# A change to a kernel

A Trainium2 kernel in raw Bass. Each change is traced through the code before it is run; then its result is given, and at the end why.

## The inputs

From the reference program:

~~~python
kernel_name = 'mk_decoder_postln_d2_seqx_r4_977c6f'
~~~

The reference program's inputs, by name, type and shape:

~~~text
x: float32 [8, 256, 512]
ctx_1024: float32 [8, 256, 256]
fside_BxSx2_0: float32 [8, 256, 2]
mask_BxS2_bf1: bool [8, 256]
L0_attn_Wq: float32 [512, 2048]
L0_attn_Wk: float32 [512, 512]
L0_attn_Wv: float32 [512, 512]
L0_attn_Wo: float32 [2048, 512]
L0_xattn_Wq: float32 [512, 2048]
L0_xattn_Wk: float32 [256, 1024]
L0_xattn_Wv: float32 [256, 1024]
L0_xattn_Wo: float32 [2048, 512]
L0_ffn_gate_w: float32 [8, 512]
L0_ffn_W: float32 [512, 512]
L0_ffn_atoms: float32 [64, 4096]
L0_ffn_expert_atom_weights: float32 [8, 64]
L0_ffn_importance: float32 [8, 4096]
L0_ffn_mask_idx: int32 [4096]
L1_attn_Wq: float32 [512, 512]
L1_attn_Wk: float32 [512, 128]
L1_attn_Wv: float32 [512, 128]
L1_attn_Wo: float32 [512, 512]
L1_xattn_Wq: float32 [512, 512]
L1_xattn_Wkv: float32 [256, 1024]
L1_xattn_Wout: float32 [512, 512]
L1_xattn_bout: float32 [512]
L1_ffn_SU_ug: float32 [512]
L1_ffn_SU_dp: float32 [2048]
L1_ffn_Wscale_ug: float32 [4096]
L1_ffn_Wscale_dp: float32 [512]
L1_ffn_W_up: float32 [2048, 512]
L1_ffn_W_gate: float32 [2048, 512]
L1_ffn_W_down: float32 [512, 2048]
~~~

## The kernel

This version passes the check below. Parts that the changes do not touch are left out, as marked.

~~~python
import numpy as np
import concourse.bass as bass
from concourse import mybir
# ... lines 4 to 9 stand in the diff
AX = mybir.AxisListType
P = 128
BATCH, SEQ, DIM = 8, 256, 512
TILES = SEQ // P
NTILE = BATCH * TILES
DC = DIM // P
# ... lines 16 to 21 stand in the diff
C_ID, C_OWN, C_BAND, C_CAUSAL, C_HAD, C_NHAD, C_COS, C_SIN, C_FREQ, C_RANK, C_BEFORE, C_SPARE, C_OWN_T, C_SLOT = (
    0, 128, 256, 512, 768, 896, 1024, 1056, 1088, 1096, 1112, 1240, 1241, 1369)
C_COLS = C_SLOT + 2 * NTILE + EXPERTS
def constants():
# ... lines 26 to 39 left out
    half = 8
# ... lines 41 to 54 left out
class Chip:
    def __init__(self, nc, ctx):
        sb = lambda name, shape, dt=FP32: ctx.enter_context(nc.sbuf_tensor(name, shape, dt))
        self.nc = nc
        self.x = sb("x_all", [P, NTILE + TILES, DIM])
# ... lines 60 to 70 stand in the diff
    def __init__(self, buf, size):
        self.buf, self.size, self.at = buf, size, 0
    def __call__(self, *shape):
        n = int(np.prod(shape))
        flat = self.buf[:, self.at:self.at + n]
        self.at += n
        assert self.at <= self.size, self.at
        names = "abcd"[:len(shape)]
        if len(shape) == 1:
            return flat
        return flat.rearrange(f"p ({' '.join(names)}) -> p {' '.join(names)}",
                              **{n_: s for n_, s in zip(names, shape)})
def clear_semaphores(nc, semaphores):
    with nc.Block() as block:
        @block.sync
        def _(sp):
            for sem in semaphores:
                sp.sem_clear(sem)
def ln_vector(dve, chip, out_banks, batch, s, it):
    for t in range(TILES):
        last = dve.tensor_tensor(chip.res[:, t, :], out_banks[t][:, :],
                                 chip.x[:, bass.ds(batch * TILES + t, 1), :], ALU.add)
    last.then_inc(s["out_read"], 1)
# ... lines 94 to 100 left out
    for _ in range(3):
# ... lines 102 to 107 left out
def ln_rows(dve, chip, batch, s):
    for t in range(TILES):
        dve.bn_stats(chip.stat[:, t, 0:6], chip.res[:, t, :])
# ... lines 111 to 115 left out
    for t in range(TILES):
        last = dve.tensor_scalar(chip.x[:, bass.ds(batch * TILES + t, 1), :], chip.res[:, t, :],
                                 chip.stat[:, t, 6:7], chip.rstd[:, t:t + 1], ALU.subtract, ALU.mult)
    last.then_inc(s["x_ready"], 1)
# ... lines 120 to 143 stand in the diff
    KVW = groups * HD
    PAIRS = H // 2
    NK, NV = groups // 2, TILES * KVW // 512
    NJ = NK + NV + PAIRS + 2 + (2 if cross else 0)
    assert NJ % 2 == 0
# ... lines 149 to 163 stand in the diff
        ctx_sb, ctxT = carve(TILES, CTX_DIM), carve(CC, SEQ)
        mask8 = carve(BATCH * SEQ // 4).bitcast(mybir.dt.uint8)
        bias, maskcol8 = carve(SEQ), carve(BATCH * TILES // 4).bitcast(mybir.dt.uint8)
        maskcol = carve(BATCH * TILES)
        mc = carve(TILES)
    kv_src = ctxT if cross else chip.xT
    KEYS = [(0, 2), (0, 2)] if cross else [(0, 1), (0, 2)]
    COL = [0, 256]
    proj = chip.bank[0:2]
    score = chip.bank[2:4]
    trans = chip.bank[4]
    obank = chip.bank[5]
    out = chip.bank[6:8]
    with c:
# ... lines 178 to 185 stand in the diff
            if cross:
                sp.dma_start(ctx_sb, ctx_dram[0, :, :].rearrange("(t p) d -> p t d", p=P)).then_inc(s["ctx_loaded"], 16)
                sp.dma_start(mask8, mask_dram.rearrange("b s -> (b s)").partition_broadcast(P)).then_inc(s["mask_loaded"], 16)
                with nc.allow_non_contiguous_dma(reason="2048 mask bytes onto the partitions"):
# ... lines 190 to 201 stand in the diff
                for j in range(2):
                    for i in range(4):
                        cc, t = 2 * j + i // 2, i % 2
                        last = pe.transpose(proj[j][:, 128 * i:128 * i + 128],
                                            chip.xs[:, t, cc * P:(cc + 1) * P], chip.ident)
# ... lines 207 to 217 stand in the diff
                    pe.wait_ge(s["ctx_loaded"], it * 16 + 16)
                    for cc in range(CC):
# ... lines 220 to 222 left out
                        last.then_inc(s["proj_ready"], 1)
                    pe.drain().then_inc(s["ctx_used"], 1)
                pe.wait_ge(w.wk_loaded, 16)
                for n in range(NK):
                    b = bank()
                    if n == 0:
                        pe.wait_ge(s["proj_copied"], it * NJ + j + 1)
                    for i in range(2):
                        g = 2 * n + i
                        for cc in range(KC):
                            last = pe.matmul(b[:, i * SEQ:(i + 1) * SEQ], wk[:, cc, g * HD:(g + 1) * HD],
                                             kv_src[:, cc, :], start=(cc == 0), stop=(cc == KC - 1))
                    last.then_inc(s["proj_ready"], 1)
                pe.wait_ge(w.wv_loaded, 16)
                for n in range(NV):
                    b = bank()
                    t, col = n % TILES, n // TILES * 512
                    for cc in range(KC):
                        last = pe.matmul(b[:, :], kv_src[:, cc, t * P:(t + 1) * P], wv[:, cc, col:col + 512],
# ... lines 242 to 255 stand in the diff
                    if h >= 2:
                        pe.wait_ge(s["masked"], it * H + h - 1)
                    g = h * groups // H
# ... lines 259 to 263 left out
                def turn(h):
                    pe.wait_ge(s["probs_ready"], it * H + h + 1)
                    if h >= 1:
                        pe.wait_ge(s["probsT_copied"], it * H + h)
# ... lines 268 to 272 left out
                def values(h):
                    pe.wait_ge(s["probsT_copied"], it * H + h + 1)
                    if h >= 1:
                        pe.wait_ge(s["heads_copied"], it * H + h)
                    g = h * groups // H
                    for k in range(TILES):
                        q0 = 0 if cross else k * P
                        last = pe.matmul(obank[:, (h % 2) * SEQ + q0:(h % 2 + 1) * SEQ], v[:, k, g * HD:(g + 1) * HD],
                                         probsT[:, h % 2, k * SEQ + q0:(k + 1) * SEQ],
                                         start=(k == 0), stop=(k == TILES - 1), skip_group_check=True)
                    last.then_inc(s["heads_ready"], 1)
                def output(h0, h1):
                    if h0 == 0:
                        pe.wait_ge(w.wo_loaded, 16)
                    pe.wait_ge(s["heads_copied"], it * H + h1)
# ... lines 288 to 291 left out
                    if h1 == H:
                        last.then_inc(s["out_ready"], 1)
                for step in range(H + 5):
# ... lines 295 to 298 left out
                    if step == H:
                        pe.wait_ge(s["xs_ready"], it + 2)
                        pe.wait_ge(s["proj_copied"], it * NJ + NJ)
# ... lines 302 to 304 left out
                    if 4 <= step < H + 4:
                        turn(step - 4)
                    if step >= 5:
                        values(step - 5)
                    if step == H + 1:
# ... lines 310 to 323 stand in the diff
                    nonlocal j
                    act.wait_ge(s["proj_ready"], it * NJ + j + 3)
                    copy(dst, proj[j % 2][:, 0:cols]).then_inc(s["proj_copied"], 1)
                    j += 1
                if cross:
                    for cc in range(CC):
                        evacuate(ctxT[:, cc, :], SEQ)
                for n in range(NK):
                    evacuate(kT[:, 2 * n:2 * n + 2, :].rearrange("p g q -> p (g q)"))
                for n in range(NV):
                    t, col = n % TILES, n // TILES * 512
                    if cross:
                        if n == 0:
                            act.wait_ge(s["bias_ready"], it + 1)
                        act.wait_ge(s["proj_ready"], it * NJ + j + 3)
                        act.activation(v[:, t, col:col + 512], proj[j % 2][:, :], ACT.Copy, scale=mc[:, t:t + 1])\
                           .then_inc(s["proj_copied"], 1)
# ... lines 341 to 343 left out
                for step in range(H + 5):
                    if step < H and step % 2 == 0:
                        evacuate(qT[:, step // 2 % 2, :])
                    if 1 <= step <= H:
                        h = step - 1
                        act.wait_ge(s["masked"], it * H + h + 1)
# ... lines 350 to 353 left out
                        last.then_inc(s["exp_ready"], 1)
                    if step == H // 2:
# ... lines 356 to 368 stand in the diff
                dve.drain()
            with dve.Fori(0, BATCH) as it:
                if cross:
# ... lines 372 to 374 left out
                    dve.tensor_scalar(bias, bias, 1.0, -LOW, ALU.subtract, ALU.mult).then_inc(s["bias_ready"], 1)
                    dve.drain()
                for step in range(H + 4):
                    if step >= 4:
                        h = step - 4
                        dve.wait_ge(s["probsT_ready"], it * H + h + 1)
                        if cross:
                            dve.tensor_copy(probsT[:, h % 2, :], trans[:, :]).then_inc(s["probsT_copied"], 1)
                        else:
                            dve.tensor_copy(probsT[:, h % 2, 0:SEQ], trans[:, 0:SEQ])
                            dve.tensor_copy(probsT[:, h % 2, SEQ + P:], trans[:, SEQ + P:])\
                               .then_inc(s["probsT_copied"], 1)
                    if step < H:
                        h = step
                        dve.wait_ge(s["scores_ready"], it * H + h + 1)
# ... lines 390 to 403 left out
                    if 1 <= step <= H:
                        h = step - 1
                        dve.wait_ge(s["exp_ready"], it * H + h + 1)
                        dve.reciprocal(inv[:, h % SLOTS, :], den[:, h % SLOTS, :])
                        dve.drain()
                        for t, (k0, nk) in enumerate(KEYS):
# ... lines 410 to 425 stand in the diff
        self.products = nc.dram_tensor("expert_products", (SLOTS_OF_TOKENS * P, DIM), FP32).ap()
# ... lines 427 to 446 stand in the diff
                .then_inc(self.set_added, 16)
            pool.wait_ge(self.set_added, 16 * (i + 1))
def start(nc, chip, x_dram, const_dram, t, atoms_dram, mix_dram, importance_dram, index_dram, load_weights):
    c = ExitStack()
    big = c.enter_context(nc.sbuf_tensor("expert_big", [P, 12288], FP32))
    carve = Carve(c.enter_context(nc.sbuf_tensor("expert_work", [P, 4096], FP32)), 4096)
    zero = t.zero[:, :]
    atoms = big[0:ATOMS, 0:NSPARSE]
    importance = big[0:EXPERTS, 4096:4096 + NSPARSE]
    same = big[:, 8192:8192 + SETS * P].rearrange("p (i s) -> p i s", i=SETS)
# ... lines 457 to 461 left out
    before = carve(SETS)
# ... lines 463 to 466 left out
    with c:
        s = {n: c.enter_context(nc.semaphore(f"{n}_e")) for n in (
# ... lines 469 to 471 left out
        c.callback(clear_semaphores, nc, list(s.values()))
        block = c.enter_context(nc.Block())
        @block.sync
        def _(sp):
            sp.dma_start(index, index_dram.rearrange("(p i) -> p i", i=SETS)).then_inc(s["index_loaded"], 16)
            sp.dma_start(mix, mix_dram).then_inc(s["mix_loaded"], 16)
            sp.dma_start(chip.const[:, :], const_dram).then_inc(s["const_loaded"], 16)
            sp.dma_start(importance, importance_dram).then_inc(s["importance_loaded"], 16)
            sp.dma_start(atoms, atoms_dram).then_inc(s["atoms_loaded"], 16)
            sp.dma_start(chip.x[:, 0:NTILE, :], x_dram.rearrange("b (t p) d -> p (b t) d", p=P)).then_inc(s["x_loaded"], 16)
            load_weights(sp)
            sp.wait_ge(s["zeros_ready"], 1)
            t.clear(sp)
            sp.wait_ge(s["x_loaded"], 16)
# ... lines 486 to 517 left out
        def _(act):
            act.wait_ge(s["mix_max"], 1)
            act.activation(mix, mix, ACT.Exp, bias=mstat[:, 1:2], accum_out=mstat[:, 2:3]).then_inc(s["mix_exp"], 1)
            act.wait_ge(s["imp_ready"], 1)
            act.activation(flat(gate), chip.bank[1][:, 0:SETS * EXPERTS], ACT.Exp, scale=-1.0)\
               .then_inc(s["imp_exp"], 1)
# ... lines 524 to 576 left out
def experts(nc, chip, t, gate_dram, w_dram):
    DVE_TILES = 8
    UNROLL = 4
    c = ExitStack()
    chip.sequence_buffers(c, "m")
    weights = c.enter_context(nc.sbuf_tensor("weights_m", [P, 26624], FP32))
    WT = weights[:, 0:DC * DIM].rearrange("p (c r) -> p c r", c=DC)
    at = DC * DIM
# ... lines 585 to 588 left out
    carve = Carve(c.enter_context(nc.sbuf_tensor("work_m", [P, 11264], FP32)), 11264)
    xT, xs = [chip.xT, carve(DC, SEQ)], [chip.xs, carve(TILES, DIM)]
    stats = carve(NTILE, 8)
    rstd, newton, variance = (carve(NTILE) for _ in range(3))
    shared = carve(2 * UNROLL * DIM)
# ... lines 594 to 600 left out
    logit, low, key, one, two, sent, place, count = (carve(NTILE, EXPERTS) for _ in range(8))
    before = carve(NTILE + 1, EXPERTS)
# ... lines 603 to 609 left out
    slot_expert_int = carve(SLOTS_OF_TOKENS).bitcast(INT32)
    tick, ticks = carve(1), carve(2 * TILES)
    rank = chip.const[:, C_RANK:C_RANK + EXPERTS].unsqueeze(1).to_broadcast([P, NTILE, EXPERTS])
# ... lines 613 to 615 left out
    wide = lambda a: a.unsqueeze(2).to_broadcast([P, NTILE, EXPERTS])
    by_tile = lambda cols: cols.rearrange("p (t e) -> p t e", t=NTILE)
    ranks, counts = (by_tile(chip.bank[1][:, i * NTILE * EXPERTS:(i + 1) * NTILE * EXPERTS]) for i in range(2))
    with c:
# ... lines 620 to 630 stand in the diff
        def _(sp):
            sp.dma_start(gate_rows, gate_dram).then_inc(s["gate_loaded"], 16)
            sp.dma_start(w_rows, w_dram.rearrange("(c p) n -> p c n", p=P)).then_inc(s["w_loaded"], 16)
            for cc in range(DC):
                if cc >= 2:
                    sp.wait_ge(s["chunk_used"], cc - 1)
# ... lines 637 to 643 stand in the diff
            with sp.Fori(1, SLOTS_OF_TOKENS // UNROLL) as it:
                for k in range(UNROLL):
                    sp.wait_ge(s["slot_turned"], it * UNROLL + k + 1 - UNROLL)
                    sp.dma_start(slot_rows[:, k, :], t.rows[bass.ds(it * (UNROLL * P) + k * P, P), :]).then_inc(slot_loaded[k], 16)
            sp.wait_ge(s["x_ready"], 2)
        @block.tensor
        def _(pe):
            def transpose_pair(pair):
                for u in range(2):
                    pe.wait_ge(s["xs_ready"], 2 * pair + u + 1)
# ... lines 654 to 686 left out
            pe.matmul(counts, chip.const[:, C_HAD:C_HAD + 1].to_broadcast([P, P]), sent, start=True, stop=True)\
              .then_inc(s["ranks_ready"], 1)
            with pe.Fori(0, BATCH // 2) as it:
                transpose_pair(it + BATCH // 2)
                for u in range(2):
                    pe.wait_ge(s["xT_copied"], 4 * it + 2 * BATCH + 2 * u + 2)
                    for tile in range(TILES):
                        pe.wait_ge(s["dense_copied"], 4 * it + 2 * u + tile + 1)
# ... lines 695 to 728 left out
        def _(act):
            copy = lambda dst, src: act.activation(dst, src, ACT.Copy)
# ... lines 731 to 784 left out
        def _(dve):
# ... lines 786 to 849 left out
            dve.tensor_copy(dest_int, dest).then_inc(s["dest_ready"], 1)
# ... lines 851 to 866 left out
            with dve.Fori(0, BATCH) as it:
                dve.wait_ge(s["dense_copied"], it * TILES + TILES + 2)
                dve.memset(tick, 0.0)
                rows = total[:, bass.ds(it * TILES, TILES), :]
# ... lines 871 to 876 left out
            with dve.Fori(1, SLOTS_OF_TOKENS // UNROLL) as it:
                for k in range(UNROLL):
                    dve.wait_ge(s["slot_done"], it * UNROLL + k + 1)
                    dve.wait_ge(stored[k], 16 * it)
                    dve.tensor_copy(product[:, k, :], out[k % 2][:, :]).then_inc(s["product_copied"], 1)
            with dve.Fori(0, BATCH // 2) as it:
                for u in range(2):
                    n = 2 * it + u
                    dve.wait_ge(back[u], 64 * it + 64)
                    dve.memset(tick, 0.0)
                    rows = [total[:, bass.ds(n * TILES + tile, 1), :] for tile in range(TILES)]
# ... lines 888 to 902 left out
            for tile in range(DVE_TILES):
                last = dve.tensor_scalar(chip.x[:, tile, :], total[:, tile, :],
                                         stats[:, tile, 6:7], rstd[:, tile:tile + 1], ALU.subtract, ALU.mult)
            last.then_inc(s["x_ready"], 1)
        @block.gpsimd
        def _(pool):
            for cc in range(DC):
                pool.wait_ge(chunk_loaded[cc % 2], 16 * (cc // 2 + 1))
                pool.tensor_copy(M[:, cc, :, 0:DIM // 2], stage[:, cc % 2, :].rearrange("p (r e) -> p e r", e=EXPERTS)[:, :, 0:DIM // 2])\
                    .then_inc(s["chunk_used2"], 1)
            pool.wait_ge(s["dest_ready"], 1)
            place_of = lambda tile, i: bass.IndirectOffsetOnAxis(ap=dest_int[:, i, tile:tile + 1].bitcast(mybir.dt.uint32), axis=0)
# ... lines 915 to 921 stand in the diff
                    pool.dma_start(t.products[bass.ds(it * (UNROLL * P) + k * P, P), :], product[:, k, :]).then_inc(stored[k], 16)
            for k in range(UNROLL):
                pool.wait_ge(stored[k], 16 * (SLOTS_OF_TOKENS // UNROLL))
            for n in range(BATCH):
                if n >= 2:
                    pool.wait_ge(returned, n - 1)
                for tile in range(TILES):
# ... lines 929 to 935 stand in the diff
        assert len(first) % 2 == 0 and len(each) % 2 == 0
        self.first, self.each = first, each
        self.name = {n: j for j, (n, _) in enumerate(each)}
        self.name_first = {n: j for j, (n, _) in enumerate(first)}
    def count(self, uses, engine):
        return sum(e == engine for _, e in uses)
    def place(self, name, batch):
        if batch is None:
# ... lines 944 to 962 left out
def rotary_tables(nc, chip, keep, fside_dram):
    NT = NTILE + TILES
    chip.rot_sin, chip.rot_cos = (keep.enter_context(nc.sbuf_tensor(n, [P, NT, HW], FP32)) for n in ("rot_sin", "rot_cos"))
    with ExitStack() as c:
        sb = lambda name, shape: c.enter_context(nc.sbuf_tensor(name, shape, FP32))
        pos = sb("pos", [P, NT, 2])
        ang, turns, red = sb("ang", [P, NT, 8]), sb("turns", [P, NT, 8]), sb("red", [P, NT, 8])
        loaded, reduced, taken = (c.enter_context(nc.semaphore(n)) for n in ("pos_loaded", "ang_reduced", "sin_taken"))
        block = c.enter_context(nc.Block())
# ... lines 972 to 976 left out
        def _(sp):
            sp.wait_ge(reduced, 1)
            with nc.allow_non_contiguous_dma(reason="two positions a token"):
                sp.dma_start(pos[:, 0:NTILE, :], fside_dram.rearrange("b (t p) a -> p (b t) a", p=P)).then_inc(loaded, 16)
        @block.scalar
        def _(act):
            for i, table in enumerate((chip.rot_sin, chip.rot_cos)):
                act.wait_ge(reduced, i + 2)
                odd = table[:, :, :].rearrange("p n (f two) -> p n f two", two=2)[:, :, :, 1]
                act.activation(odd, red[:, :, :], ACT.Sin).then_inc(taken, 1)
# ... lines 987 to 1015 left out
def attention_narrow(nc, chip, wq_dram, wk_dram, wv_dram, wo_dram, ctx_dram=None, bias_dram=None,
                     fside_dram=None):
    cross = ctx_dram is not None
    tag = "y" if cross else "c"
    KC = CC if cross else DC
    KVH = NH if cross else 8
    KW = KVH * HW
# ... lines 1023 to 1029 left out
    sb = lambda name, shape, dt=FP32: c.enter_context(nc.sbuf_tensor(f"{name}_{tag}", shape, dt))
    wq, wo = sb("wq", [P, DC, DIM]), sb("wo", [P, DC, DIM])
    wk, wv = sb("wk", [P, KC, KW]), sb("wv", [P, KC, KW])
# ... lines 1033 to 1045 left out
        ctx_sb, ctxT = sb("ctx", [P, TILES, CTX_DIM]), sb("ctxT", [P, CC, SEQ])
# ... lines 1047 to 1068 left out
    with c:
# ... lines 1070 to 1074 left out
        block = c.enter_context(nc.Block())
# ... lines 1076 to 1078 left out
        def _(sp):
            sp.dma_start(wk[:, :, :], wk_dram.rearrange("(c p) n -> p c n", p=P)).then_inc(s["wk_loaded"], 16)
            sp.dma_start(wq[:, :, :], wq_dram.rearrange("(c p) n -> p c n", p=P)).then_inc(s["wq_loaded"], 16)
            sp.dma_start(wv[:, :, :], wv_dram.rearrange("(c p) n -> p c n", p=P)).then_inc(s["wv_loaded"], 16)
            if cross:
                sp.dma_start(ctx_sb[:, :, :], ctx_dram[0, :, :].rearrange("(t p) d -> p t d", p=P))\
                  .then_inc(s["ctx_loaded"], 16)
            sp.dma_start(wo[:, :, :], wo_dram.rearrange("(c p) n -> p c n", p=P)).then_inc(s["wo_loaded"], 16)
            if cross:
                sp.dma_start(bout[:, :], bias_dram.partition_broadcast(P)).then_inc(s["bias_loaded"], 16)
                with sp.Fori(1, BATCH) as it:
                    sp.wait_ge(s["ctx_used"], it)
                    sp.dma_start(ctx_sb[:, :, :], ctx_dram[bass.ds(it, 1), :, :].rearrange("b (t p) d -> p (b t) d", p=P))\
                      .then_inc(s["ctx_loaded"], 16)
                sp.wait_ge(s["ctx_used"], BATCH)
                sp.dma_start(ctx_sb[:, :, :], ctx_dram[0, :, :].rearrange("(t p) d -> p t d", p=P))\
                  .then_inc(s["ctx_loaded"], 16)
            sp.wait_ge(s["x_ready"], BATCH)
# ... lines 1097 to 1106 left out
        def _(pe):
# ... lines 1108 to 1115 left out
            def prepare(name, batch, par):
# ... lines 1117 to 1133 left out
                elif name[0] in "qkv" and name[1] != "T":
# ... lines 1135 to 1143 left out
                    w, src, chunks = {"q": (wq, chip.xT, DC), "k": (wk, kv_src, KC), "v": (wv, kv_src, KC)}[name[0]]
                    width = DIM if name[0] == "q" else KW
# ... lines 1146 to 1192 left out
            def values(h, batch, par):
                pe.wait_ge(s["exp_ready"], batch * NH + h + 1)
                if h % 8 == 0 and h >= 16:
                    pe.wait_ge(s["heads_copied"], batch * 4 + h // 8 - 1)
                r = VW * (h % 4)
                b = hbank[h // 8 % 2]
                col = h // 4 % 2 * SEQ
                kh = h if cross else h // 4
                for k in range(TILES):
                    q0 = 0 if cross else k * P
                    last = pe.matmul(b[r:r + VW, col + q0:col + SEQ], v[:, par, k, kh, :],
                                     probsT[:, h % PTS, k * SEQ + q0:(k + 1) * SEQ],
                                     start=(k == 0), stop=(k == TILES - 1), skip_group_check=True)
                last.then_inc(s["values_ready"], 1)
                if h % 8 == 7:
                    pe.drain().then_inc(s["heads_ready"], 1)
# ... lines 1209 to 1266 left out
        def _(act):
            copy = lambda dst, src: act.activation(dst, src, ACT.Copy)
# ... lines 1269 to 1325 left out
        def _(dve):
# ... lines 1327 to 1330 left out
            def rotate(name, batch, par):
# ... lines 1332 to 1336 left out
                width = heads_ * HW
# ... lines 1338 to 1356 left out
                if q:
                    d = parts[:, t, :, :].rearrange("p h (r l w) -> p l h r w", r=2, l=2)
                    hi, lo = [d[:, 0]], [d[:, 1]]
                elif cross:
                    d = parts[:, t, :, :].rearrange("p h (l r w) -> p l h r w", r=2, l=2)
                    hi, lo = [d[:, 0]], [d[:, 1]]
                else:
                    d = flat_parts[:, 0:KVH * P].rearrange("p (h c l r w) -> p l c h r w", c=2, r=2, l=2, w=HW)
                    hi, lo = [d[:, 0, 0], d[:, 0, 1]], [d[:, 1, 0], d[:, 1, 1]]
# ... lines 1366 to 1401 left out
            def negate():
                dve.drain()
                hi, lo = neg_hl[:, :, :, 0, :], neg_hl[:, :, :, 1, :]
# ... lines 1405 to 1470 left out
INTER = 2048
MC = INTER // P
BLOCK = 2
# ... lines 1474 to 1477 left out
def hadamard_inputs(nc, chip, y_hi, y_lo, down, sign_up_dram, down_dram, scale_down_dram):
    with ExitStack() as c:
        sb = lambda name, shape: c.enter_context(nc.sbuf_tensor(name, shape, FP32))
        rows = sb("down_rows", [P, DC, INTER])
        sign, scale = sb("sign_up", [P, DC]), sb("scale_down", [P, DC])
        half, folded = sb("half_turned", [P, DC, SEQ]), sb("folded", [P, DC, SEQ])
        chip.sequence_buffers(c, "h")
        xs, xT = chip.xs, chip.xT
# ... lines 1486 to 1491 left out
        block = c.enter_context(nc.Block())
        @block.sync
        def _(sp):
            with nc.allow_non_contiguous_dma(reason="512 signs and scales onto the partitions"):
                sp.dma_start(sign[:, :], sign_up_dram.rearrange("(c p) -> p c", p=P)).then_inc(s["small_loaded"], 16)
                sp.dma_start(scale[:, :], scale_down_dram.rearrange("(c p) -> p c", p=P)).then_inc(s["small_loaded"], 16)
            for o in range(DC):
                sp.dma_start(rows[:, o, :], down_dram[o * P:(o + 1) * P, :]).then_inc(rows_loaded[o], 16)
        @block.tensor
        def _(pe):
            for b in range(BATCH + 1):
                chunks = (2 * b, 2 * b + 1) if b < BATCH else ()
# ... lines 1504 to 1535 left out
        def _(act):
            copy = lambda dst, src, **k: act.activation(dst, src, ACT.Copy, **k)
# ... lines 1538 to 1565 left out
        def _(dve):
# ... lines 1567 to 1572 left out
            def butterfly(dst, src, first, w):
                lo, hi = src[:, first:first + w], src[:, first + w:first + 2 * w]
# ... lines 1575 to 1607 left out
def hadamard_ffn(nc, chip, sign_up_dram, sign_down_dram, scale_up_dram, scale_down_dram,
                 up_dram, gate_dram, down_dram):
    with ExitStack() as c:
        sb = lambda name, shape, dt=FP32: c.enter_context(nc.sbuf_tensor(name, shape, dt))
# ... lines 1612 to 1614 left out
        rows = sb("ug_rows", [P, BLOCK, 2, DIM])
# ... lines 1616 to 1626 left out
        block = c.enter_context(nc.Block())
# ... lines 1628 to 1630 left out
        def _(sp):
# ... lines 1632 to 1635 left out
            def load(blk):
                for kind, w in enumerate((gate_dram, up_dram)):
                    src = w[bass.ds(blk * (BLOCK * P), BLOCK * P), :].rearrange("(c p) n -> p c n", p=P)
                    sp.dma_start(rows[:, :, kind, :], src).then_inc(s["rows_loaded"], 16)
# ... lines 1640 to 1724 left out
        def _(dve):
# ... lines 1726 to 1741 left out
            def pair_of_blocks(i, upper):
                for par in range(2):
# ... lines 1744 to 1759 left out
                    for g in range(NGROUP):
                        split_weights(blk + 1, 1 - par, g)
                        for m in range(BLOCK):
# ... lines 1763 to 1768 left out
                            dve.tensor_tensor(h_lo[:, g % 2, m, :], h[:, :], h_hi[:, g % 2, m, :].bitcast(FP32),
                                              ALU.subtract).then_inc(s["h_lo_ready"], 1)
# ... lines 1771 to 1777 left out
def last_norm(nc, chip, out_dram):
    NT = 4
    with ExitStack() as c:
        sb = lambda name, shape: c.enter_context(nc.sbuf_tensor(name, shape, FP32))
        stat, agg = sb("last_stat", [P, NTILE, 6]), sb("last_agg", [P, NTILE, 2])
        var, rstd, newton = sb("last_var", [P, NTILE]), sb("last_rstd", [P, NTILE]), sb("last_newton", [P, NTILE])
        done, stored = c.enter_context(nc.semaphore("rows_done")), c.enter_context(nc.semaphore("rows_stored"))
        block = c.enter_context(nc.Block())
        @block.sync
        def _(sp):
            out = out_dram.rearrange("b (t p) d -> p (b t) d", p=P)
            for i in range(NTILE // NT):
                sp.wait_ge(done, i + 1)
                sp.dma_start(out[:, i * NT:(i + 1) * NT, :], chip.x[:, i * NT:(i + 1) * NT, :]).then_inc(stored, 16)
            sp.wait_ge(stored, 16 * (NTILE // NT))
        @block.vector
        def _(dve):
            for i in range(NTILE // NT):
                r = slice(i * NT, (i + 1) * NT)
                for t in range(i * NT, (i + 1) * NT):
                    dve.bn_stats(stat[:, t, :], chip.x[:, t, :])
                dve.drain()
                for t in range(i * NT, (i + 1) * NT):
                    dve.bn_aggr(agg[:, t, :], stat[:, t, :])
                dve.drain()
                rsqrt(dve, rstd[:, r], agg[:, r, 1], var[:, r], newton[:, r])
                for t in range(i * NT, (i + 1) * NT):
                    last = dve.tensor_scalar(chip.x[:, t, :], chip.x[:, t, :], agg[:, t, 0:1], rstd[:, t:t + 1],
                                             ALU.subtract, ALU.mult)
                last.then_inc(done, 1)
def decoder(nc, x, ctx_1024, fside, mask, const, a0_wq, a0_wk, a0_wv, a0_wo, x0_wq, x0_wk, x0_wv, x0_wo,
            gate_w, ffn_w, atoms, mix, importance, mask_idx, a1_wq, a1_wk, a1_wv, a1_wo,
            x1_wq, x1_wkv, x1_wout, x1_bout, su_ug, su_dp, ws_ug, ws_dp, w_up, w_gate, w_down, out):
# ... lines 1811 to 1825 stand in the diff
        hadamard_ffn(nc, chip, su_ug, su_dp, ws_ug, ws_dp, w_up, w_gate, w_down)
        last_norm(nc, chip, out)
_INS = ['x', 'ctx_1024', 'fside_BxSx2_0', 'mask_BxS2_bf1', 'const', 'L0_attn_Wq', 'L0_attn_Wk', 'L0_attn_Wv', 'L0_attn_Wo',
# ... lines 1829 to 1845 left out
~~~

## The check

Each version is built for the chip and then run in the instruction-level simulator with its race detector on. The run must end, and the outputs must be finite and agree with the reference within bounds. A version can fail by a data race, a semaphore race, a deadlock, NaN or inf, wrong values, a read of memory that it has not written, or a refusal by the build. The simulator fills memory that was never written with NaN and refuses most reads of bytes that still belong to an earlier tile.

## Change 1, to the kernel above

~~~diff
--- before.py
+++ after.py
@@ -4,6 +4,7 @@
 from contextlib import ExitStack
 FP32 = mybir.dt.float32
 INT32 = mybir.dt.int32
+FP32R = mybir.dt.float32r
 BF16 = mybir.dt.bfloat16
 ALU = mybir.AluOpType
 ACT = mybir.ActivationFunctionType
@@ -16,6 +17,7 @@
 CTX_DIM = 256
 CC = CTX_DIM // P
 EXPERTS, ATOMS, NSPARSE = 8, 64, 4096
+SETS = NSPARSE // P
 LOW = -1e30
 FLOOR = -3e38
 EPS = 1e-5
@@ -60,11 +62,19 @@
         self.const = sb("const", [P, C_COLS])
         self.ident = self.const[:, C_ID:C_ID + P]
         self.bank = [ctx.enter_context(nc.psum_tensor(f"bank{i}", [P, 512], FP32)) for i in range(8)]
-    def sequence_buffers(self, ctx, tag):
+        ring = lambda name, n: [ctx.enter_context(nc.semaphore(f"{name}{i}")) for i in range(n)]
+        self.lo_stored = {tag: ring(f"lo_stored_{tag}", 2) for tag in "sx"}
+        self.lo_there = {tag: ring(f"lo_there_{tag}", 2) for tag in "sx"}
+        self.products_stored, self.products_back = ring("products_stored", 4), ring("products_back", 2)
+        self.set_added, self.rows_sent = (ctx.enter_context(nc.semaphore(n)) for n in ("set_added", "rows_sent"))
+    def sequence_buffers(self, ctx, tag, shared=None):
         sb = lambda name, shape: ctx.enter_context(self.nc.sbuf_tensor(f"{name}_{tag}", shape, FP32))
         self.xs = sb("x_static", [P, TILES, DIM])
-        self.xT = sb("xT", [P, DC, SEQ])
-        self.res = sb("residual", [P, TILES, DIM])
+        if shared is None:
+            self.xT = sb("xT", [P, DC, SEQ])
+            self.res = sb("residual", [P, TILES, DIM])
+        else:
+            self.res = shared[:, 0:TILES * DIM // SEQ, :].rearrange("p a b -> p (a b)").rearrange("p (t d) -> p t d", t=TILES)
         self.stat = sb("ln_stats", [P, TILES, 8])
         self.var, self.rstd, self.newton = (sb(n, [P, TILES]) for n in ("ln_var", "ln_rstd", "ln_newton"))
 class Carve:
@@ -120,24 +130,27 @@
 QCHUNKS = 4
 class WideWeights:
     def __init__(self, nc, ctx, tag, groups, kv_chunks):
-        sb = lambda name, chunks, width: ctx.enter_context(nc.sbuf_tensor(f"{name}_{tag}", [P, chunks, width], FP32))
+        sb = lambda name, chunks, width, dt=FP32: ctx.enter_context(nc.sbuf_tensor(f"{name}_{tag}", [P, chunks, width], dt))
         self.wk, self.wv = sb("wk", kv_chunks, groups * P), sb("wv", kv_chunks, groups * P)
-        self.wq, self.wo = sb("wq", DC, 16 * P), sb("wo", 16, DIM)
-        sem = lambda name: ctx.enter_context(nc.semaphore(f"{name}_loaded_{tag}"))
-        self.wk_loaded, self.wv_loaded, self.wo_loaded = sem("wk"), sem("wv"), sem("wo")
-        self.wq_loaded = [sem(f"wq{i}") for i in range(QCHUNKS)]
-    def load(self, sp, wq_dram, wk_dram, wv_dram, wo_dram):
+        self.wq_hi, self.wo = sb("wq_hi", DC, 16 * P, FP32R), sb("wo", 16, DIM)
+        self.wq_whole = self.wo[:, :, :].rearrange("p a b -> p (a b)").rearrange("p (c n) -> p c n", c=DC)
+        sem = lambda name: ctx.enter_context(nc.semaphore(f"{name}_{tag}"))
+        self.wk_loaded, self.wv_loaded, self.wo_loaded = sem("wk_loaded"), sem("wv_loaded"), sem("wo_loaded")
+        self.wq_loaded = [sem(f"wq{i}_loaded") for i in range(QCHUNKS)]
+        self.wq_rounded = sem("wq_rounded")
+    def columns(self, i):
+        n = 16 * P // QCHUNKS
+        return slice(i * n, (i + 1) * n)
+    def load(self, sp, wq_dram, wk_dram, wv_dram):
         rows = lambda a: a.rearrange("(c p) n -> p c n", p=P)
         sp.dma_start(self.wk[:, :, :], rows(wk_dram)).then_inc(self.wk_loaded, 16)
         sp.dma_start(self.wv[:, :, :], rows(wv_dram)).then_inc(self.wv_loaded, 16)
-        n = 16 * P // QCHUNKS
         for i in range(QCHUNKS):
-            sp.dma_start(self.wq[:, :, i * n:(i + 1) * n], rows(wq_dram)[:, :, i * n:(i + 1) * n])\
+            sp.dma_start(self.wq_whole[:, :, self.columns(i)], rows(wq_dram)[:, :, self.columns(i)])\
               .then_inc(self.wq_loaded[i], 16)
-        sp.dma_start(self.wo[:, :, :], rows(wo_dram)).then_inc(self.wo_loaded, 16)
     def semaphores(self):
-        return [self.wk_loaded, self.wv_loaded, self.wo_loaded] + self.wq_loaded
-def attention_wide(nc, chip, w, groups, scale, load=None, ctx_dram=None, mask_dram=None, pool_work=None):
+        return [self.wk_loaded, self.wv_loaded, self.wo_loaded, self.wq_rounded] + self.wq_loaded
+def attention_wide(nc, chip, w, groups, scale, wo_dram, load=None, ctx_dram=None, mask_dram=None, table=None):
     H, HD = 16, 128
     cross = ctx_dram is not None
     KC = CC if cross else DC
@@ -149,15 +162,20 @@
     SLOTS = 5
     tag = "x" if cross else "s"
     c = ExitStack()
-    chip.sequence_buffers(c, tag)
-    wk, wv, wq, wo = w.wk, w.wv, w.wq, w.wo
-    carve = Carve(c.enter_context(nc.sbuf_tensor(f"work_{tag}", [P, 14848], FP32)), 14848)
+    x_parts = [c.enter_context(nc.sbuf_tensor(f"xT_{n}_{tag}", [P, DC, SEQ], FP32R)) for n in ("hi", "lo")]
+    x_hi, x_lo = x_parts
+    wq_lo = [c.enter_context(nc.sbuf_tensor(f"wq_lo{i}_{tag}", [P, DC, 2 * HD], FP32R)) for i in range(2)]
+    wq_lo_dram = nc.dram_tensor(f"wq_lo_{tag}", (H // 2, P, DC, 2 * HD), FP32R).ap()
+    wk, wv, wo = w.wk, w.wv, w.wo
+    WORK = 14848 if cross else 10880
+    carve = Carve(c.enter_context(nc.sbuf_tensor(f"work_{tag}", [P, WORK], FP32)), WORK)
     qT = carve(2, 512)
     kT = carve(groups, SEQ)
     v = carve(TILES, KVW)
     probs = carve(SLOTS, 2 * SEQ)
     probsT = carve(2, 2 * SEQ)
     oT = carve(H, SEQ)
+    chip.sequence_buffers(c, tag, oT if cross else None)
     mx, neg, den, inv = carve(SLOTS, 2), carve(SLOTS, 2), carve(SLOTS, 2), carve(SLOTS, 2)
     tick = carve(1)
     if cross:
@@ -178,8 +196,13 @@
         s = {n: c.enter_context(nc.semaphore(f"{n}_{tag}")) for n in (
             "xs_ready", "proj_ready", "proj_copied",
             "scores_ready", "masked", "exp_ready", "probs_ready", "probsT_ready",
-            "probsT_copied", "heads_ready", "heads_copied", "out_ready", "x_ready", "out_read", "ctx_loaded", "ctx_used", "mask_loaded", "bias_ready")}
-        c.callback(clear_semaphores, nc, list(s.values()) + w.semaphores())
+            "probsT_copied", "heads_ready", "heads_copied", "out_ready", "x_ready", "out_read", "ctx_loaded", "ctx_used", "mask_loaded", "bias_ready",
+            "x_lo_ready")}
+        lo_made = [c.enter_context(nc.semaphore(f"lo_made{i}_{tag}")) for i in range(2)]
+        lo_stored, lo_there = chip.lo_stored[tag], chip.lo_there[tag]
+        c.callback(clear_semaphores, nc, list(s.values()) + lo_made + w.semaphores())
+        def queries_done(it, pair):
+            return it * NJ + (NJ - 2 - PAIRS) + pair + 3
         block = c.enter_context(nc.Block())
         @block.sync
         def _(sp):
@@ -190,12 +213,46 @@
                     sp.dma_start(maskcol8, mask_dram.rearrange("b (t p) -> p (b t)", p=P)).then_inc(s["mask_loaded"], 16)
             if load:
                 w.load(sp, *load)
+            for slot in range(2):
+                sp.wait_ge(lo_made[slot], PAIRS // 2)
+            sp.dma_start(wo[:, :, :], wo_dram.rearrange("(c p) n -> p c n", p=P)).then_inc(w.wo_loaded, 16)
+            if table:
+                table.clear_rows(sp)
             if cross:
                 with sp.Fori(1, BATCH) as it:
                     sp.wait_ge(s["ctx_used"], it)
                     sp.dma_start(ctx_sb, ctx_dram[bass.ds(it, 1), :, :].rearrange("b (t p) d -> p (b t) d", p=P))\
                       .then_inc(s["ctx_loaded"], 16)
             sp.wait_ge(s["x_ready"], BATCH)
+        @block.gpsimd
+        def _(pool):
+            for pair in range(PAIRS):
+                cols, slot = slice(2 * pair * HD, 2 * (pair + 1) * HD), pair % 2
+                whole, hi = w.wq_whole[:, :, cols], w.wq_hi[:, :, cols]
+                if pair % (PAIRS // QCHUNKS) == 0:
+                    pool.wait_ge(w.wq_loaded[pair * QCHUNKS // PAIRS], 16)
+                pool.tensor_copy(hi, whole).then_inc(w.wq_rounded, 1)
+                pool.wait_ge(w.wq_rounded, pair + 1)
+                if pair >= 2:
+                    pool.wait_ge(s["proj_ready"], queries_done(0, pair - 2))
+                    pool.wait_ge(lo_stored[slot], 16 * (pair // 2))
+                pool.tensor_tensor(wq_lo[slot][:, :, :], whole, hi.bitcast(FP32), ALU.subtract).then_inc(lo_made[slot], 1)
+                pool.wait_ge(lo_made[slot], pair // 2 + 1)
+                pool.dma_start(wq_lo_dram[pair, :, :, :], wq_lo[slot][:, :, :]).then_inc(lo_stored[slot], 16)
+            for slot in range(2):
+                pool.wait_ge(lo_stored[slot], 16 * (PAIRS // 2))
+            def read_back(it, sets):
+                for pair in range(PAIRS):
+                    pool.wait_ge(s["proj_ready"], queries_done(it, pair - 2) if pair >= 2 else queries_done(it - 1, pair + PAIRS - 2))
+                    pool.dma_start(wq_lo[pair % 2][:, :, :], wq_lo_dram[pair, :, :, :]).then_inc(lo_there[pair % 2], 16)
+                    if sets:
+                        n = (it - 1) * PAIRS + pair
+                        table.add_sets(pool, range(sets * n, sets * (n + 1)))
+            WITH_SETS = 2 if table else 0
+            for it in range(1, BATCH):
+                read_back(it, SETS // (WITH_SETS * PAIRS) if it <= WITH_SETS else 0)
+            for slot in range(2):
+                pool.wait_ge(lo_there[slot], 16 * (PAIRS // 2) * (BATCH - 1))
         @block.tensor
         def _(pe):
             def transpose_x():
@@ -207,11 +264,13 @@
                     last.then_inc(s["proj_ready"], 1)
             pe.wait_ge(s["xs_ready"], 1)
             transpose_x()
-            with pe.Fori(0, BATCH) as it:
+            def sequence(it):
                 j = 0
                 def bank():
                     nonlocal j
                     pe.wait_ge(s["proj_copied"], it * NJ + j + 1)
+                    if j < 2:
+                        pe.wait_ge(s["x_lo_ready"], 2 * it + j + 1)
                     j += 1
                     return proj[(j - 1) % 2]
                 if cross:
@@ -242,14 +301,20 @@
                                          start=(cc == 0), stop=(cc == KC - 1))
                     last.then_inc(s["proj_ready"], 1)
                 def query(pair):
-                    if pair % (PAIRS // QCHUNKS) == 0:
-                        pe.wait_ge(w.wq_loaded[pair * QCHUNKS // PAIRS], 16)
+                    if isinstance(it, int):
+                        pe.wait_ge(lo_made[pair % 2], pair // 2 + 1)
+                    else:
+                        pe.wait_ge(lo_there[pair % 2], (it - 1) * (16 * (PAIRS // 2)) + 16 * (pair // 2 + 1))
                     b = bank()
                     for i in range(2):
                         h = 2 * pair + i
-                        for cc in range(DC):
-                            last = pe.matmul(b[:, i * SEQ:(i + 1) * SEQ], wq[:, cc, h * HD:(h + 1) * HD],
-                                             chip.xT[:, cc, :], start=(cc == 0), stop=(cc == DC - 1))
+                        n = 0
+                        hi, lo = w.wq_hi[:, :, h * HD:(h + 1) * HD], wq_lo[pair % 2][:, :, i * HD:(i + 1) * HD]
+                        for wq, x in ((hi, x_hi), (hi, x_lo), (lo, x_hi)):
+                            for cc in range(DC):
+                                last = pe.matmul(b[:, i * SEQ:(i + 1) * SEQ], wq[:, cc, :],
+                                                 x[:, cc, :], start=(n == 0), stop=(n == 3 * DC - 1))
+                                n += 1
                     last.then_inc(s["proj_ready"], 1)
                 def scores(h):
                     pe.wait_ge(s["proj_copied"], it * NJ + (NJ - 2 - PAIRS) + h // 2 + 3)
@@ -310,14 +375,20 @@
                         output(6, 12)
                 output(12, H)
                 assert j == NJ
+            sequence(0)
+            with pe.Fori(1, BATCH) as it:
+                sequence(it)
         @block.scalar
         def _(act):
             copy = lambda dst, src: act.activation(dst, src, ACT.Copy)
-            xt_half = lambda i: chip.xT[:, 2 * i:2 * i + 2, :].rearrange("p c q -> p (c q)")
+            def take_x(i):
+                half = lambda a: a[:, 2 * i:2 * i + 2, :].rearrange("p c q -> p (c q)")
+                last = copy(half(x_hi), proj[i][:, :])
+                return last if cross else copy(half(chip.xT), proj[i][:, :])
             copy(chip.xs[:, :, :], chip.x[:, 0:TILES, :]).then_inc(s["xs_ready"], 1)
             for i in range(2):
                 act.wait_ge(s["proj_ready"], i + 1)
-                copy(xt_half(i), proj[i][:, :]).then_inc(s["proj_copied"], 1)
+                take_x(i).then_inc(s["proj_copied"], 1)
             with act.Fori(0, BATCH) as it:
                 j = 0
                 def evacuate(dst, cols=512):
@@ -356,13 +427,22 @@
                         copy(chip.xs[:, :, :], chip.x[:, bass.ds(it * TILES + TILES, TILES), :]).then_inc(s["xs_ready"], 1)
                     if step == H:
                         for i in range(2):
-                            evacuate(xt_half(i))
+                            act.wait_ge(s["proj_ready"], it * NJ + j + 3)
+                            take_x(i).then_inc(s["proj_copied"], 1)
+                            j += 1
                     if step >= 5:
                         h = step - 5
                         act.wait_ge(s["heads_ready"], it * H + h + 1)
                         copy(oT[:, h, :], obank[:, (h % 2) * SEQ:(h % 2 + 1) * SEQ]).then_inc(s["heads_copied"], 1)
         @block.vector
         def _(dve):
+            def take_x_lo(n):
+                for i in range(2):
+                    dve.wait_ge(s["proj_copied"], n * NJ + i + 1)
+                    half = lambda a: a[:, 2 * i:2 * i + 2, :].rearrange("p c q -> p (c q)")
+                    dve.tensor_tensor(half(x_lo), proj[i][:, :], half(x_hi).bitcast(FP32), ALU.subtract)\
+                       .then_inc(s["x_lo_ready"], 1)
+            take_x_lo(0)
             if cross:
                 dve.wait_ge(s["mask_loaded"], 32)
                 dve.tensor_copy(maskcol, maskcol8)
@@ -410,16 +490,15 @@
                             pr = probs[:, h % SLOTS, COL[t]:COL[t] + nk * P]
                             last = dve.tensor_scalar(pr, pr, inv[:, h % SLOTS, t:t + 1], None, ALU.mult)
                         last.then_inc(s["probs_ready"], 1)
+                    if step == H:
+                        take_x_lo(it + 1)
                 dve.wait_ge(s["out_ready"], it + 1)
                 ln_vector(dve, chip, out, it, s, it)
-        if pool_work:
-            block.gpsimd(pool_work)
-SETS = NSPARSE // P
 TABLE_ROWS = DIM * DIM + P
 SLOTS_OF_TOKENS = 2 * NTILE + EXPERTS
 ZERO_PARTS = 16
 class ExpertTable:
-    def __init__(self, nc, ctx):
+    def __init__(self, nc, chip, ctx):
         sb = lambda name, width, dt: ctx.enter_context(nc.sbuf_tensor(name, [P, width], dt))
         self.table = nc.dram_tensor("expert_table", (TABLE_ROWS, EXPERTS), FP32).ap()
         self.rows = nc.dram_tensor("expert_rows", (SLOTS_OF_TOKENS * P, DIM), FP32).ap()
@@ -427,20 +506,24 @@
         self.zero = sb("table_zero", DIM * DIM * EXPERTS // ZERO_PARTS // P, FP32)
         self.dest = sb("table_dest", SETS, INT32)
         self.summed = sb("table_summed", SETS * EXPERTS, FP32)
-        self.table_clear, self.set_added = (ctx.enter_context(nc.semaphore(n)) for n in ("table_clear", "set_added"))
-        ctx.callback(clear_semaphores, nc, [self.table_clear, self.set_added])
+        self.set_added = chip.set_added
+        self.table_clear, self.rows_clear = (ctx.enter_context(nc.semaphore(n)) for n in ("table_clear", "rows_clear"))
+        ctx.callback(clear_semaphores, nc, [self.table_clear, self.rows_clear])
     def clear(self, sp):
         part = DIM * DIM // ZERO_PARTS
         for i in range(ZERO_PARTS):
             sp.dma_start(self.table[i * part:(i + 1) * part, :].rearrange("(p n) e -> p (n e)", p=P), self.zero[:, :])\
               .then_inc(self.table_clear, 16)
         sp.dma_start(self.table[ZERO_PARTS * part:, :], self.zero[:, 0:EXPERTS]).then_inc(self.table_clear, 16)
+    def clear_rows(self, sp):
         for i in range(0, SLOTS_OF_TOKENS, 2):
             sp.dma_start(self.rows[i * P:(i + 2) * P, :].rearrange("(p n) d -> p (n d)", p=P), self.zero[:, 0:2 * DIM])\
-              .then_inc(self.table_clear, 16)
-    def add_sets(self, pool):
-        pool.wait_ge(self.table_clear, 16 * (ZERO_PARTS + 1 + SLOTS_OF_TOKENS // 2))
-        for i in range(SETS):
+              .then_inc(self.rows_clear, 16)
+    def add_sets(self, pool, sets):
+        if 0 in sets:
+            pool.wait_ge(self.table_clear, 16 * (ZERO_PARTS + 1))
+            pool.wait_ge(self.rows_clear, 16 * (SLOTS_OF_TOKENS // 2))
+        for i in sets:
             pool.indirect_dma_start(
                 out=self.table, out_offset=bass.IndirectOffsetOnAxis(ap=self.dest[:, i:i + 1].bitcast(mybir.dt.uint32), axis=0),
                 in_=self.summed[:, i * EXPERTS:(i + 1) * EXPERTS], in_offset=None, compute_op=ALU.add)\
@@ -620,11 +703,11 @@
         s = {n: c.enter_context(nc.semaphore(f"{n}_m")) for n in (
             "w_loaded", "gate_loaded", "chunk_used", "chunk_used2", "wT_ready", "wT_copied", "xs_ready",
             "xT_ready", "xT_copied", "logits_ready", "logits_read", "margin_ready", "exp_ready", "sent_ready",
-            "ranks_ready", "dest_ready", "slots_known", "rows_sent", "dense_ready", "dense_copied", "slot_turned",
+            "ranks_ready", "dest_ready", "slots_known", "dense_ready", "dense_copied", "slot_turned",
             "slot_copied", "slot_done", "product_copied", "stats_ready", "x_ready")}
         ring = lambda name, n: [c.enter_context(nc.semaphore(f"{name}{i}_m")) for i in range(n)]
-        chunk_loaded, slot_loaded, stored, back = (
-            ring("chunk_loaded", 2), ring("slot_loaded", UNROLL), ring("stored", UNROLL), ring("back", 2))
+        chunk_loaded, slot_loaded = ring("chunk_loaded", 2), ring("slot_loaded", UNROLL)
+        stored, back = chip.products_stored, chip.products_back
         returned = c.enter_context(nc.semaphore("returned_m"))
         block = c.enter_context(nc.Block())
         @block.sync
@@ -637,7 +720,7 @@
                     sp.wait_ge(s["chunk_used2"], cc - 1)
                 sp.dma_start(stage[:, cc % 2, :], t.table[cc * P * DIM:(cc + 1) * P * DIM, :].rearrange("(p r) e -> p (r e)", p=P))\
                   .then_inc(chunk_loaded[cc % 2], 16)
-            sp.wait_ge(s["rows_sent"], 16 * 2 * NTILE)
+            sp.wait_ge(chip.rows_sent, 16 * 2 * NTILE)
             sp.wait_ge(s["wT_copied"], DC + 1)
             for k in range(UNROLL):
                 sp.dma_start(slot_rows[:, k, :], t.rows[k * P:(k + 1) * P, :]).then_inc(slot_loaded[k], 16)
@@ -915,7 +998,7 @@
             for tile in range(NTILE):
                 for i in range(2):
                     pool.indirect_dma_start(out=t.rows, out_offset=place_of(tile, i), in_=chip.x[:, tile, :], in_offset=None)\
-                        .then_inc(s["rows_sent"], 16)
+                        .then_inc(chip.rows_sent, 16)
             with pool.Fori(0, SLOTS_OF_TOKENS // UNROLL) as it:
                 for k in range(UNROLL):
                     pool.wait_ge(s["product_copied"], it * UNROLL + k + 3)
@@ -929,7 +1012,6 @@
                     for i in range(2):
                         pool.indirect_dma_start(out=fetched[:, n % 2, tile, i, :], out_offset=None, in_=t.products,
                                                 in_offset=place_of(TILES * n + tile, i)).then_inc(back[n % 2], 16)
-FP32R = mybir.dt.float32r
 NH, HW, VW = 32, 16, 32
 class Uses:
     def __init__(self, first, each):
@@ -1811,15 +1893,15 @@
     with ExitStack() as ctx:
         chip = Chip(nc, ctx)
         with ExitStack() as c:
-            table = ExpertTable(nc, c)
+            table = ExpertTable(nc, chip, c)
             weights = WideWeights(nc, c, "s", 4, DC)
             start(nc, chip, x, const, table, atoms, mix, importance, mask_idx,
-                  lambda sp: weights.load(sp, a0_wq, a0_wk, a0_wv, a0_wo))
-            attention_wide(nc, chip, weights, 4, 1 / 128, pool_work=table.add_sets)
+                  lambda sp: weights.load(sp, a0_wq, a0_wk, a0_wv))
+            attention_wide(nc, chip, weights, 4, 1 / 128, a0_wo, table=table)
         with ExitStack() as c:
             weights = WideWeights(nc, c, "x", 8, CC)
             attention_wide(nc, chip, weights, 8, float(np.float32(1) / np.sqrt(np.float32(128))),
-                           (x0_wq, x0_wk, x0_wv, x0_wo), ctx_1024, mask)
+                           x0_wo, (x0_wq, x0_wk, x0_wv), ctx_1024, mask)
         experts(nc, chip, table, gate_w, ffn_w)
         attention_narrow(nc, chip, a1_wq, a1_wk, a1_wv, a1_wo)
         attention_narrow(nc, chip, x1_wq, x1_wkv[:, 0:DIM], x1_wkv[:, DIM:], x1_wout, ctx_1024, x1_bout, fside)
~~~

### Trace

**1. Hunks in order.**
- FP32R and SETS move to the top.
- `Chip` gains rings `lo_stored`/`lo_there` (per tag, 2 each), `products_stored`(4), `products_back`(2), `set_added` and `rows_sent`, none of them cleared.
- `sequence_buffers` may place `res` in `shared`.
- `WideWeights`: FP32R `wq_hi`, with `wq_whole` a view of `wo`'s bytes; `wo` is no longer loaded in `load`.
- `attention_wide`: `x_hi`, `x_lo`, two `wq_lo` slots, a DRAM copy, and work size 10880 or 14848.
- sync: `wo` load and `clear_rows` after `lo_made`.
- gpsimd: split, store, read back, `add_sets` in pieces.
- tensor: `x_lo_ready` waits, three-term queries, sequence 0 peeled.
- scalar: `take_x`. vector: `take_x_lo`.
- ExpertTable, experts and decoder: renamed semaphores and arguments.

**2. Space.** In s: x_all 36864 B, const 1409*4 = 5636, table 5248, wk+wv 16384, wq_hi+wo 65536, x parts and wq_lo 16384, work 43520, xs+xT+res 12288, small 88. The sum is 201948 B. In x: 36864+5636+16384+65536+16384+59392+4096+88 = 204380 B. The Trainium skill gives about 208 KiB usable, 212992 B, so both fit by more than 8 KB. The carve for s needs 3*1024+2560+1024+4096+41 = 10793, under 10880. For cross it needs 14655, under 14848.

**3. `wq_whole` over `wo`.** Could the `wo` DMA overwrite columns still being split? sync waits `lo_made[slot]` >= 4 for both slots. Each slot gets four increments, attached to the subtracts that are the last readers of `whole`. Pool waits each `wq_loaded` chunk (pairs 0,2,4,6; 512 columns = two pairs), so the original load has landed too. Could this delay block PE? Pair 7's subtract needs query 5, early in sequence 0. The printed outputs start at step H or later, and `output` waits `wo_loaded` at h0 == 0. No cycle forms.

**4. Query count.** `queries_done(it, pair)` = it*NJ + NJ-2-PAIRS + pair + 3. For s, NJ = 2+2+8+2 = 14. Two initial transposes, four K/V groups, then query 0 makes 7; the formula gives 14-10+0+3 = 7. For cross, NJ = 20: 2+2+4+4+1 = 13, and the formula gives 13. PE alone increments `proj_ready`.

**5. `wq_lo` slots, sequence 0.** Pair 2 reuses slot 0 after `queries_done(0, 0)` and `lo_stored[0]` >= 16, so both the PE reads and the DMA read are over. Pair 7 waits query 5 and `lo_stored[1]` >= 48, three stores. PE query(pair) waits `lo_made[pair % 2]` >= pair//2+1, and `wq_hi` was confirmed by `wq_rounded` before that subtract issued.

**6. Later sequences.** Before `read_back`, Pool waits 64 on each `lo_stored`, so the DRAM rows have landed. it=1, pair 0 waits query 6 of sequence 0; pair 1 waits query 7; pair 2 waits query 0 of sequence 1. PE waits `lo_there` >= (it-1)*64 + 16*(pair//2+1): 16 for it=1 pair 0, and 448 for it=7 pairs 6 and 7. Two DMAs on one `lo_there` cannot overlap, because pair 2's issue waits query 0, which waited for pair 0's full 16. The last Pool wait is 64*7 = 448, so no transfer outlives the slots.

**7. FP32R and DMA.** Does an FP32R destination need a special queue? The Trainium skill's DMA page says a float32r destination always casts, and casting is limited to GpSimd. Both `wq_lo` transfers are `pool.dma_start`. The weight loads on sync remain FP32 to FP32. GpSimd operands are all SBUF. The matmul pairs two FP32R operands, and each has an FP32R-typed producer: ACT, DVE, Pool or the casting DMA.

**8. `x_lo` and banks 0, 1.** DVE reads `proj[i]` after `proj_copied` n*NJ+i+1; ACT is then finished with that bank and works on the other. Could PE overwrite the bank first? `bank()` for j=0 and j=1 waits `x_lo_ready` 2*it+1 and 2*it+2, exactly the increments of `take_x_lo(it)`. `proj_copied` alone would not have protected this read. x_hi and x_lo are rewritten only after the end-of-sequence transposes, which follow every query on PE, and MATMULs complete in program order. In s, `take_x` makes two ACT copies with the increment on the second; ScalarE is FIFO, so x_hi is written as well.

**9. Does `take_x_lo(it + 1)` at DVE step H lock?** It needs ACT's step H `take_x`, which needs PE's transposes at step H. Those need `xs_ready` (ACT step H//2) and all query evacuations, both earlier. DVE's step 16 first serves `probsT_ready` for h=12, from `turn(12)`, which PE issues after the transposes and which needs only probs 12. ACT's exp for h=15 needs `masked` from DVE step 15. Every wait points backwards.

**10. `res` over `oT` in cross.** `res` covers heads 0 to 3, 4*256 = 1024 words. DVE writes it after `out_ready`, when PE has read all of oT. In the next sequence ACT writes oT only after `heads_ready`, which needs `probsT_copied` from DVE, after the normalisation and the `dve.drain()` that follows the bias. The old `chip.xT` has no use in cross: `kv_src` is ctxT and `take_x` returns early.

**11. Peeled sequence.** `nonlocal j` now binds to `sequence`'s j. `isinstance(it, int)` selects `lo_made` only for trip 0. The three-term sum starts at n=0 and stops at n=11; the bank's two halves are sequential groups, so the second start harms no open sum.

**12. Table.** 32//(2*8) = 2 sets per pair, with n from 0 to 15, covers sets 0 to 31 once. In cross the condition `it <= 0` is false first, so the zero divisor is never evaluated. `rows_clear` and `table_clear` are both waited on with set 0, before their clear. `zero` lives in the table's stack. `rows_sent` is renamed at both its increment and its wait. Other uses in experts' left-out lines are not visible.

**13. Weighing.** The riskiest new access is DVE's late read of `proj[i]`, closed by `pe.wait_ge(s["x_lo_ready"], 2 * it + j + 1)`. Next come the slot reuses, closed by `queries_done` and `lo_stored`. Residual risk lies in builder handling of FP32R on GpSimd and in unseen lines. No fault was found; the forecast is a pass.

Verdict before the run: it passes the check (chance of passing: 82 in 100).

### Result

The version passed the check.

## Why change 1 passed

A near version failed with a semaphore race:

~~~text
SemaphoreRace: Pool (I-4327) drains, which waits for semaphore $100 lo_stored0 to reach 128, the software DGE's count for the DMAs it queued on it, but the semaphore is at 64 after being decremented or cleared without a dma_reset: on hardware Pool is still waiting (dma_reset the semaphore before clearing it).
~~~

From that version to this one:

~~~diff
--- before.py
+++ after.py
@@ -64,5 +64,6 @@
         self.bank = [ctx.enter_context(nc.psum_tensor(f"bank{i}", [P, 512], FP32)) for i in range(8)]
         ring = lambda name, n: [ctx.enter_context(nc.semaphore(f"{name}{i}")) for i in range(n)]
-        self.lo_stored, self.lo_there = ring("lo_stored", 2), ring("lo_there", 2)
+        self.lo_stored = {tag: ring(f"lo_stored_{tag}", 2) for tag in "sx"}
+        self.lo_there = {tag: ring(f"lo_there_{tag}", 2) for tag in "sx"}
         self.products_stored, self.products_back = ring("products_stored", 4), ring("products_back", 2)
         self.set_added, self.rows_sent = (ctx.enter_context(nc.semaphore(n)) for n in ("set_added", "rows_sent"))
@@ -199,6 +200,6 @@
             "x_lo_ready")}
         lo_made = [c.enter_context(nc.semaphore(f"lo_made{i}_{tag}")) for i in range(2)]
-        lo_stored, lo_there = chip.lo_stored, chip.lo_there
-        c.callback(clear_semaphores, nc, list(s.values()) + lo_made + lo_stored + lo_there + w.semaphores())
+        lo_stored, lo_there = chip.lo_stored[tag], chip.lo_there[tag]
+        c.callback(clear_semaphores, nc, list(s.values()) + lo_made + w.semaphores())
         def queries_done(it, pair):
             return it * NJ + (NJ - 2 - PAIRS) + pair + 3
~~~

The easiest place to break was reuse of the split-weight semaphores. `attention_wide` runs twice, tag `s` then `x`, and each run queues four `pool.dma_start(wq_lo_dram[pair, ...])` per slot, so `lo_stored[slot]` gains 4 × 16 = 64 a run.

The near version had one ring, `self.lo_stored, self.lo_there = ring("lo_stored", 2), ring("lo_there", 2)`, and put both in the `clear_semaphores` callback. After the second run the software DGE had counted 128 queued on `lo_stored0`, while the clear after the first run had put the semaphore back to 0, so the second run brought it only to 64. That is the message's "reach 128 ... is at 64".

The rule comes from the message: a semaphore that Pool's DMAs increment may not be cleared without a `dma_reset` if Pool's DMAs increment it again afterwards, because Pool's drain then still waits for the total.

The passing version keeps it with `self.lo_stored = {tag: ring(f"lo_stored_{tag}", 2) for tag in "sx"}`, the same for `lo_there`, and a callback that lists only `list(s.values()) + lo_made + w.semaphores()`.

Dropping the clear alone would not do (not run): in `x` a shared ring would start at 64, so `pool.wait_ge(lo_stored[slot], 16 * (pair // 2))` would be met at once and order nothing. One ring per tag starts at 0, as the Trainium skill's DMA page asks at first DMA use.

On a chip. No chip run of this version is shown, and a pass in the simulator leaves that open.

The trace in hindsight. The forecast was right. The slot waits of steps 5 and 6 and their 16, 64 and 448 counts recount correctly.

Step 9 is false in one clause: it says that `turn(12)` "needs only probs 12", but `turn` also waits `pe.wait_ge(s["probsT_copied"], it * H + h)`, the copy of head 11. DVE makes that copy at step 15, so the step's conclusion stands. Step 1 noted the new rings as "none of them cleared", but no later step asked why, or what a clear between the two runs would do. The pass was therefore reached without the rule that the near version broke.

Step 3's point on where outputs start and step 9's on `masked` rest partly on left-out lines. The result settles, for the builder and simulator, step 13's doubt about FP32R on GpSimd.

To carry over. When Pool-issued DMAs increment a semaphore in a phase that runs more than once, check that no teardown clears it without a `dma_reset`, and, where it is not cleared, that each run has its own semaphore or offsets its waits by the earlier count.
